# A change to a kernel

A Trainium2 kernel in Tile. Each change is traced through the code before it is run; then its result is given, and at the end why.

## The inputs

From the reference program:

~~~python
kernel_name = 'mk_xattn_seq_d1_seqx_r2_879c67'
_drawn_inputs = setup_inputs
def setup_inputs(seed: int=0):
    np.random.seed(seed)
    _w = jnp.asarray
    def _rec_inputs():
        import jax
        import jax.numpy as jnp
        _rk = jax.random.key(seed)
        x = 7.22e-05 + 1 * jax.random.normal(jax.random.fold_in(_rk, 1), (32, 256, 1024), jnp.float32)
        _lenS = 256 - jax.random.randint(jax.random.fold_in(_rk, 7), (32,), 0, max(1, 256 // 4) + 1, jnp.int32)
        _lenS2 = 256 - jax.random.randint(jax.random.fold_in(_rk, 8), (32,), 0, max(1, 256 // 4) + 1, jnp.int32)
        _ctx_2048P = jax.random.normal(jax.random.fold_in(_rk, 11), (32, 16, 1024), jnp.float32)
        _ctx_2048c = jax.random.dirichlet(jax.random.fold_in(_rk, 511), 0.3 * jnp.ones((16,), jnp.float32), (32, 256))
        _ctx_2048t = jnp.einsum('bsk,bkd->bsd', _ctx_2048c, _ctx_2048P)
        _ctx_2048t = _ctx_2048t * jax.lax.rsqrt(jnp.mean(jnp.square(_ctx_2048t)) + 1e-12) * 0.953939
        ctx_2048 = 4.13588e-05 + 0.999923 * (_ctx_2048t + 0.3 * jax.random.normal(jax.random.fold_in(_rk, 611), (32, 256, 1024), jnp.float32))
        return (x, ctx_2048)
    x, ctx_2048 = _rec_inputs()
    def _L0_xattn_setup():
        import jax, jax.numpy as jnp
        import numpy as np
        B, C, N = (8, 256, 1024)
        key = jax.random.key(seed)
        ks = jax.random.split(key, 7)
        s = 1.0 / np.sqrt(C)
        return {'x': jax.random.normal(ks[0], (B, C, N), dtype=jnp.float32), 'y': jax.random.normal(ks[1], (B, C, N), dtype=jnp.float32), 'w_qk': jax.random.normal(ks[2], (C, C), dtype=jnp.float32) * s, 'w_v': jax.random.normal(ks[3], (C, C), dtype=jnp.float32) * s, 'b_v': jax.random.normal(ks[4], (C,), dtype=jnp.float32) * s, 'w_t': jax.random.normal(ks[5], (C, C), dtype=jnp.float32) * s, 'b_t': jax.random.normal(ks[6], (C,), dtype=jnp.float32) * s}
    _L0_xattn_all = _L0_xattn_setup()
    _L0_xattn_in = {k: v for k, v in _L0_xattn_all.items() if k in ('w_qk', 'w_v', 'b_v', 'w_t', 'b_t')}
    del _L0_xattn_all
    return {'x': x, 'ctx_2048': ctx_2048, 'L0_xattn_w_qk': _L0_xattn_in['w_qk'], 'L0_xattn_w_v': _L0_xattn_in['w_v'], 'L0_xattn_b_v': _L0_xattn_in['b_v'], 'L0_xattn_w_t': _L0_xattn_in['w_t'], 'L0_xattn_b_t': _L0_xattn_in['b_t']}
def setup_inputs(seed=0):
    import zlib
    import numpy as np
    out = dict(_drawn_inputs(seed))
    spreads = {}
    factors = {}
    for name, (base, spread) in spreads.items():
        noise = np.random.default_rng([zlib.crc32(name.encode()), seed]).standard_normal(out[name].shape)
        drawn = base * np.exp(spread * noise) if base else spread * noise
        out[name] = jnp.asarray(drawn.astype(out[name].dtype))
    for name, factor in factors.items():
        out[name] = (out[name] * factor).astype(out[name].dtype)
    return out
~~~

## The kernel

This version passes the check below.

~~~python
from contextlib import ExitStack, nullcontext
import concourse.bass as bass
import concourse.tile as tile
from concourse import mybir
from concourse.bass import ts
from concourse.masks import make_identity
from concourse._compat import with_exitstack
F32 = mybir.dt.float32
F32R = mybir.dt.float32r
AF = mybir.ActivationFunctionType
ALU = mybir.AluOpType
AX = mybir.AxisListType
class Plan:
    SEEN = 0.06
    class Op:
        pass
    def __init__(self):
        self.ops, self.writer, self.readers = [], {}, {}
    def add(self, engine, busy, lag, reads, writes, trace, port=0.0, early=0.0):
        op = Plan.Op()
        op.at, op.engine, op.busy, op.lag, op.port, op.trace = len(self.ops), engine, busy, lag, port, trace
        op.early = early
        op.needs = {}
        def need(other):
            if other is not None and other is not op and not (other.engine == engine == "pe"):
                op.needs[other.at] = other
        for r in reads:
            need(self.writer.get(r))
            if r.startswith("bank"):
                for other in self.readers.get(r, ()):
                    if other.engine != engine:
                        need(other)
        for w in writes:
            need(self.writer.get(w))
            for other in self.readers.get(w, ()):
                need(other)
        for r in reads:
            self.readers.setdefault(r, []).append(op)
        for w in writes:
            self.writer[w] = op
            self.readers[w] = []
        self.ops.append(op)
    def order(self):
        ops = self.ops
        behind, before, last = {}, {}, None
        for op in ops:
            op.feeds = []
        for op in ops:
            for other in op.needs.values():
                other.feeds.append(op)
            if op.engine == "pe":
                if last is not None:
                    behind[last.at], before[op.at] = op, last
                last = op
        for op in reversed(ops):
            due = [f.due - op.busy - op.lag - self.SEEN for f in op.feeds]
            if op.at in behind:
                due.append(behind[op.at].due - op.busy)
            op.due = min(due, default=0.0) - op.early
        left = [len(op.needs) + (op.at in before) for op in ops]
        can = [0.0] * len(ops)
        free, ready, held, out = {}, {}, 0.0, []
        for op in ops:
            free.setdefault(op.engine, 0.0)
            if not left[op.at]:
                ready.setdefault(op.engine, []).append(op)
        while len(out) < len(ops):
            start, engine = min(
                (max(free[e], min(can[op.at] for op in some)), e) for e, some in ready.items() if some
            )
            within = start + self.LOOK
            op = min((o for o in ready[engine] if can[o.at] <= within), key=lambda o: (o.due, o.at))
            ready[engine].remove(op)
            t = max(free[engine], can[op.at])
            busy, done = op.busy, op.busy + op.lag
            if engine == "dve" and op.port and held > t:
                done = held - t + op.port
                busy, held = done, t + done
                free["pool"] = max(free["pool"], held)
            if engine == "pool" and op.port:
                held = t + op.port
            op.start = t
            free[engine] = t + busy
            out.append(op)
            nexts = [(f, t + done + self.SEEN) for f in op.feeds]
            if op.at in behind:
                nexts.append((behind[op.at], t + busy))
            for f, when in nexts:
                can[f.at] = max(can[f.at], when)
                left[f.at] -= 1
                if not left[f.at]:
                    ready.setdefault(f.engine, []).append(f)
        self.span = max(op.start + op.busy + op.lag for op in ops)
        return out
    def emit(self):
        best = None
        for look in (0.0, 0.15, 0.3):
            self.LOOK = look
            out = self.order()
            if best is None or self.span < best[0]:
                best = self.span, out
        self.span, out = best
        for op in out:
            op.trace()
SET_UP = (
    "G x0 x1 fH00 fH10 fH01 fH11 T fR00 fR10 fR01 fR11 Q fL00 fL10 fL01 fL11 y b"
)
FIRST = (
    "V0 V1^ E0 E1 W0^ W1^ E2 X A0 E3 A1 E4 A2 E5 A3 E6 A4 E7 A5 Y2 A6 k1 S Y3 A7 k0 v0 O"
)
STEADY = (
    "V1^ E0 E1 W0^ W1^ E2 X A0 E3 A1 E4 A2 E5 A3 E6 A4 E7 A5 Y2 A6 k1 S Y3 A7 k0 v0 O"
)
LAST = (
    "V1^ E0 E1 E2 A0 E3 A1 E4 A2 E5 A3 E6 A4 R E7 A5 A6 S a0 a1 D0 D1 F0 F1"
)
@with_exitstack
def kernel_body(
    ctx: ExitStack,
    tc: tile.TileContext,
    x: bass.AP,
    y: bass.AP,
    w_qk: bass.AP,
    w_v: bass.AP,
    b_v: bass.AP,
    w_t: bass.AP,
    b_t: bass.AP,
    out: bass.AP,
):
    nc = tc.nc
    B, C, N = x.shape
    P = 128
    KC = C // P
    NT = N // P
    MB = 512
    MH = N // MB
    HT = NT // 2
    EPS = 1e-7
    G32 = 32
    NG = P // G32
    NB = N // G32
    UP = 4096.0
    FORMS = 3
    HIGH, LOW, REST = range(FORMS)
    ORDER = (HIGH, REST, LOW)
    NY = 2
    NE = 3
    const = ctx.enter_context(tc.tile_pool(name="const", bufs=1))
    ps_m = ctx.enter_context(tc.tile_pool(name="ps_m", bufs=1, space=bass.MemoryType.PSUM))
    one = ctx.enter_context(tc.tile_pool(name="one", bufs=1))
    class InOrder:
        def __init__(self, engine):
            self.engine = engine
            self.last = None
        def __getattr__(self, name):
            def call(*args, **kwargs):
                behind = nullcontext() if self.last is None else tc.issue_after(self.last.ins)
                with behind:
                    self.last = getattr(self.engine, name)(*args, **kwargs)
                return self.last
            return call
    pe, dve, act, pool, sync = (InOrder(g) for g in (nc.tensor, nc.vector, nc.scalar, nc.gpsimd, nc.sync))
    plan = Plan()
    def on_pe(count, columns, reads, writes, trace):
        plan.add("pe", count * max(columns / 2400 + 1 / 75, 1 / 9), 0.163, reads, writes, trace)
    def on_act(columns, reads, writes, trace, more=0.0):
        plan.add("act", columns / 1200 + 0.1 + more, 0.09, reads, writes, trace)
    def on_dve(columns, reads, writes, trace):
        plan.add("dve", columns / 960 + 0.16, 0.0, reads, writes, trace)
    def dve_in_sbuf(columns, reads, writes, trace):
        busy = columns / 960 + 0.07
        plan.add("dve", busy, 0.0, reads, writes, trace, port=busy)
    def dve_small(busy, reads, writes, trace):
        plan.add("dve", busy, 0.0, reads, writes, trace)
    def on_pool(columns, reads, writes, trace):
        busy = columns * 2.25 / 1024 + 0.12
        plan.add("pool", busy, 0.0, reads, writes, trace, port=busy)
    def by_sync(landing, reads, writes, trace):
        plan.add("sync", 0.4, landing, reads, writes, trace)
    def by_act(landing, reads, writes, trace):
        plan.add("act", 0.4, landing, reads, writes, trace)
    def by_pool(landing, reads, writes, trace):
        plan.add("pool", 1.2, landing, reads, writes, trace)
    def value(v):
        return v.bitcast(F32)
    def flat(p):
        return p.rearrange("p h m -> p (h m)")
    def accumulate(into, from_):
        pool.dma_start(into, from_, accum_op=ALU.add)
    few = const.tile([P, P], F32, name="few")
    parts = const.tile([P, NB, NG + 1], F32, name="parts")
    sc = const.tile([P, NB, 1], F32, name="sc")
    ubias = const.tile([P, KC, 1], F32, name="ubias")
    xbias = const.tile([P, KC, 1], F32, name="xbias")
    gw, vw, tw = (const.tile([P, FORMS, KC, C], F32R, name=name) for name in ("gw", "vw", "tw"))
    xf = one.tile([P, FORMS, KC, N], F32R, name="xf")
    gf = one.tile([P, FORMS, KC, N], F32R, name="gf")
    uf = [one.tile([P, FORMS, HT * C], F32R, name=f"uf{q}") for q in range(MH)]
    yf = [one.tile([P, FORMS, KC, MB], F32R, name=f"yf{i}") for i in range(NY)]
    ef = [one.tile([P, FORMS, N], F32R, name=f"ef{i}") for i in range(NE)]
    xr = one.tile([P, KC, N], F32, name="xr")
    yr = [one.tile([P, KC, MB], F32, name=f"yr{i}") for i in range(NY)]
    xo = one.tile([P, KC, N], F32, name="xo")
    xe = one.tile([P, KC, N], F32, name="xe")
    z = one.tile([P, KC, N], F32, name="z")
    acc = one.tile([P, N], F32, name="acc")
    rc = one.tile([P, N], F32, name="rc")
    small = one.tile([P, 3, NT, 1], F32, name="small")
    wtb = one.tile([P, KC], F32, name="wtb")
    nbias = one.tile([P, KC, 1], F32, name="nbias")
    banks = ps_m.tile([P, 8, MB], F32, name="banks")
    def pair(j):
        return banks[:, 2 * j : 2 * j + 2]
    def in_pair(j):
        return [f"bank{2 * j}", f"bank{2 * j + 1}"]
    def matmul(into, lhs, rhs, start, stop):
        pe.matmul(into, lhs, rhs, start=start, stop=stop, skip_group_check=True)
    turn = [0, 1]
    def next_pair():
        j = turn.pop(0)
        turn.append(j)
        return j
    def load_y(q, direct=False):
        b, half = divmod(q, MH)
        s = q % NY
        f, r = yf[s], yr[s]
        name = {j: f"yf{s}{j}" for j in ORDER}
        from_ = y[b].rearrange("(k p) n -> p k n", p=P)[:, :, ts(half, MB)]
        by_sync(7.0, [], [f"yr{s}"], lambda: sync.dma_start(r, from_))
        on_act(N, [f"yr{s}"], [name[HIGH]], lambda: act.copy(f[:, HIGH], r))
        if direct:
            on_pool(
                N, [f"yr{s}", name[HIGH]], [name[REST]],
                lambda: pool.tensor_tensor(f[:, REST], r, value(f[:, HIGH]), ALU.subtract),
            )
        else:
            on_act(N, [name[HIGH]], [name[REST]], lambda: act.mul(f[:, REST], value(f[:, HIGH]), -1.0))
            by_pool(9.0, [name[REST]], [name[REST]], lambda: accumulate(f[:, REST], from_))
        on_act(N, [name[HIGH]], [name[LOW]], lambda: act.mul(f[:, LOW], value(f[:, HIGH]), 1.0 / UP))
        if direct:
            on_pool(
                N, [name[LOW], name[REST]], [name[LOW]],
                lambda: pool.tensor_tensor(f[:, LOW], value(f[:, LOW]), value(f[:, REST]), ALU.add),
            )
        else:
            by_pool(
                8.0, [name[LOW], name[REST]], [name[LOW]],
                lambda: accumulate(value(f[:, LOW]), value(f[:, REST])),
            )
    def x_names(j, k, halves=range(MH)):
        return [f"xf{j}{k}{h}" for h in halves]
    def load_x(b):
        for k in range(KC):
            def of(k=k):
                raw = [f"xr{k}{h}" for h in range(MH)]
                by_sync(6.0, [], raw, lambda: sync.dma_start(xr[:, k], x[b, ts(k, P)]))
                on_act(N, raw, x_names(HIGH, k), lambda: act.copy(xf[:, HIGH, k], xr[:, k]))
                on_pool(
                    N, raw + x_names(HIGH, k), x_names(REST, k),
                    lambda: pool.tensor_tensor(xf[:, REST, k], xr[:, k], value(xf[:, HIGH, k]), ALU.subtract),
                )
                on_act(
                    N, x_names(HIGH, k), x_names(LOW, k),
                    lambda: act.mul(xf[:, LOW, k], value(xf[:, HIGH, k]), 1.0 / UP),
                )
                by_pool(
                    9.0, x_names(LOW, k) + x_names(REST, k), x_names(LOW, k),
                    lambda: accumulate(value(xf[:, LOW, k]), value(xf[:, REST, k])),
                )
            of()
    def channels(j_pair, w, w_name, i, first=True, j_order=ORDER):
        both = pair(j_pair)
        for h in range(MH):
            for j in j_order:
                def of(h=h, j=j):
                    for k in range(KC):
                        matmul(
                            both[:, h], w[:, j, k, ts(i, P)], xf[:, j, k, ts(h, MB)],
                            first and j == j_order[0] and k == 0, j == j_order[-1] and k == KC - 1,
                        )
                on_pe(
                    KC, MB, [f"{w_name}{j}{k}" for k in range(KC)] + [f"xf{j}{k}{h}" for k in range(KC)],
                    [in_pair(j_pair)[h]], of,
                )
    def right(j_pair, forms, names):
        p, at = flat(pair(j_pair)), in_pair(j_pair)
        on_act(N, at, names[0], lambda: act.mul(forms[0], p, 1.0 / UP))
        on_dve(
            N, at + names[0], names[1],
            lambda: dve.scalar_tensor_tensor(forms[1], value(forms[0]), -UP, p, ALU.mult, ALU.add),
        )
        on_dve(
            N, at + names[1], names[2],
            lambda: dve.scalar_tensor_tensor(forms[2], p, 1.0 / UP, value(forms[1]), ALU.mult, ALU.subtract),
        )
    def key_forms(j_pair, i):
        right(j_pair, [gf[:, j, i] for j in range(FORMS)], [[f"gf{j}{i}"] for j in range(FORMS)])
    def keys(b, i):
        j = next_pair()
        channels(j, gw, "gw", i)
        key_forms(j, i)
    def values(b, q, j_pair):
        p = pair(j_pair)
        for t in range(HT):
            for j in ORDER:
                def of(t=t, j=j):
                    for k in range(KC):
                        matmul(
                            p[:, t // 2, ts(t % 2, C)], xf[:, j, k, ts(q * HT + t, P)], vw[:, j, k],
                            t % 2 == 0 and j == ORDER[0] and k == 0, j == ORDER[-1] and k == KC - 1,
                        )
                on_pe(
                    KC, C, [f"vw{j}"] + [f"xf{j}{k}{q}" for k in range(KC)], [in_pair(j_pair)[t // 2]], of
                )
        right(j_pair, [uf[q][:, j] for j in range(FORMS)], [[f"uf{q}{j}"] for j in range(FORMS)])
    def straight(b, c, j_pair):
        channels(j_pair, tw, "tw", c)
        p = flat(pair(j_pair))
        on_act(
            N, in_pair(j_pair) + ["bias"], [f"xe{c}"],
            lambda: act.activation(xe[:, c], p, AF.Identity, bias=xbias[:, c], scale=1.0),
        )
    def energy(b, n):
        jp = next_pair()
        s, e = (b * MH + n // HT) % NY, n % NE
        both, at, f = pair(jp), in_pair(jp), ef[n % NE]
        for h in range(MH):
            for j in ORDER:
                def of(h=h, j=j):
                    for k in range(KC):
                        matmul(
                            both[:, h], yf[s][:, j, k, ts(n % HT, P)], gf[:, j, k, ts(h, MB)],
                            j == ORDER[0] and k == 0, j == ORDER[-1] and k == KC - 1,
                        )
                on_pe(KC, MB, [f"yf{s}{j}"] + [f"gf{j}{k}" for k in range(KC)], [at[h]], of)
        p = flat(both)
        low, rs, ri = (small[:, i, n] for i in range(3))
        nm = {i: f"small{i}{n}" for i in range(3)}
        names = {j: [f"ef{e}{j}{h}" for h in range(MH)] for j in ORDER}
        on_dve(N, at, [nm[0]], lambda: dve.tensor_reduce(low, p, AX.X, ALU.min))
        on_act(
            N, at + [nm[0]], at + [nm[1]],
            lambda: act.activation(p, p, AF.Exp, bias=low, scale=-1.0, accum_out=rs), more=0.193,
        )
        dve_small(0.18, [nm[1]], [nm[2]], lambda: dve.reciprocal(ri, rs))
        def halves(h):
            ph, to, a = both[:, h], f[:, :, ts(h, MB)], acc[:, ts(h, MB)]
            high, rest = names[HIGH][h], names[REST][h]
            on_act(MB, [at[h], nm[2]], [high], lambda: act.mul(to[:, HIGH], ph, ri))
            on_dve(
                MB, [at[h], nm[2], high], [rest],
                lambda: dve.scalar_tensor_tensor(
                    to[:, REST], ph, ri, value(to[:, HIGH]), ALU.mult, ALU.subtract
                ),
            )
            if n == 0:
                on_dve(MB, [at[h], nm[2]], [f"acc{h}"], lambda: dve.tensor_scalar(a, ph, ri, None, ALU.mult))
            else:
                on_dve(
                    MB, [at[h], nm[2], f"acc{h}"], [f"acc{h}"],
                    lambda: dve.scalar_tensor_tensor(a, ph, ri, a, ALU.mult, ALU.add),
                )
        for h in range(MH):
            halves(h)
        on_act(N, names[HIGH], names[LOW], lambda: act.mul(f[:, LOW], value(f[:, HIGH]), 1.0 / UP))
        on_pool(
            N, names[LOW] + names[REST], names[LOW],
            lambda: pool.tensor_tensor(f[:, LOW], value(f[:, LOW]), value(f[:, REST]), ALU.add),
        )
    def attention(b, n, channels_=range(KC)):
        u, f = uf[n // HT][:, :, ts(n % HT, C)], ef[n % NE]
        steps = [(j, c, h) for j in ORDER for c in channels_ for h in range(MH)]
        if len(channels_) == 1:
            steps = [(j, c, h) for c in channels_ for h in range(MH) for j in ORDER]
        for j, c, h in steps:
            on_pe(
                1, MB, [f"uf{n // HT}{j}", f"ef{n % NE}{j}{h}"], [in_pair(2 + c)[h]],
                lambda j=j, c=c, h=h: matmul(
                    pair(2 + c)[:, h], u[:, j, ts(c, P)], f[:, j, ts(h, MB)],
                    n == 0 and j == ORDER[0], n == NT - 1 and j == ORDER[-1],
                ),
            )
    def sums(b):
        dve_small(
            1.235, ["acc0", "acc1"], ["parts"],
            lambda: dve.tensor_reduce(
                parts[:, :, 0], acc.rearrange("p (j r) -> p j r", r=G32), AX.X, ALU.add, apply_transpose=True
            ),
        )
        s = sc[:, :, 0]
        def moved(out_, in_):
            dve.tensor_reduce(out_, in_.unsqueeze(2), AX.X, ALU.add)
        def small_ops():
            for a in range(1, NG):
                moved(parts[:G32, :, a], parts[ts(a, G32), :, 0])
            dve.tensor_reduce(s[:G32], parts[:G32], AX.X, ALU.add)
            dve.reciprocal(s[:G32], s[:G32])
            moved(s[G32 : 2 * G32], s[:G32])
            moved(s[2 * G32 :], s[: 2 * G32])
        dve_small(1.4, ["parts"], ["sc", "parts"], small_ops)
        dve_small(
            1.25, ["sc"], ["rc"],
            lambda: dve.transpose(rc.rearrange("p (j r) -> p j r", r=G32), sc.to_broadcast([P, NB, G32])),
        )
    def finish(b):
        for c in range(KC):
            def of(c=c):
                p = flat(pair(2 + c))
                on_dve(
                    N, in_pair(2 + c) + ["rc", "bias"], [f"z{c}"],
                    lambda: dve.scalar_tensor_tensor(z[:, c], p, ubias[:, c], rc, ALU.add, ALU.mult),
                )
                on_pool(
                    N, [f"z{c}", f"xe{c}"], [f"z{c}"],
                    lambda: pool.tensor_tensor(z[:, c], z[:, c], xe[:, c], ALU.add),
                )
                on_act(N, [f"z{c}"], [f"z{c}"], lambda: act.activation(z[:, c], z[:, c], AF.Relu))
                by_sync(6.0, [], [f"xo{c}"], lambda: sync.dma_start(xo[:, c], x[b, ts(c, P)]))
                on_pool(
                    N, [f"z{c}", f"xo{c}"], [f"z{c}"],
                    lambda: pool.tensor_tensor(z[:, c], z[:, c], xo[:, c], ALU.add),
                )
                by_sync(2.6, [f"z{c}"], [f"stored{c}"], lambda: sync.dma_start(out[b, ts(c, P)], z[:, c]))
            of()
    def ready_end(b):
        for c in range(KC):
            def of(c=c):
                by_sync(6.0, [], [f"xo{c}"], lambda: sync.dma_start(xo[:, c], x[b, ts(c, P)]))
                on_act(
                    N, [f"xo{c}", "bias"], [f"xo{c}"],
                    lambda: act.activation(xo[:, c], xo[:, c], AF.Identity, bias=xbias[:, c], scale=1.0),
                )
            of()
    def divided(c):
        for h in range(MH):
            def of(c=c, h=h):
                p = pair(2 + c)[:, h]
                on_dve(
                    MB, [in_pair(2 + c)[h], "rc", "bias"], [in_pair(2 + c)[h]],
                    lambda: dve.scalar_tensor_tensor(p, p, ubias[:, c], rc[:, ts(h, MB)], ALU.add, ALU.mult),
                )
            of()
    def end(b, c):
        p = pair(2 + c)
        for h in range(MH):
            cuts = [(0, MB)] if (c, h) != (KC - 1, MH - 1) else [(0, MB // 2), (MB // 2, MB)]
            for lo, hi in cuts:
                for j in ORDER:
                    def of(h=h, j=j, lo=lo, hi=hi):
                        for k in range(KC):
                            matmul(
                                p[:, h, lo:hi], tw[:, j, k, ts(c, P)], xf[:, j, k, h * MB + lo : h * MB + hi],
                                False, j == ORDER[-1] and k == KC - 1,
                            )
                    on_pe(
                        KC, hi - lo, [f"tw{j}{k}" for k in range(KC)] + [f"xf{j}{k}{h}" for k in range(KC)],
                        [in_pair(2 + c)[h]], of,
                    )
                def piece(h=h, lo=lo, hi=hi):
                    at = slice(h * MB + lo, h * MB + hi)
                    on_dve(
                        hi - lo, [in_pair(2 + c)[h], f"xo{c}", "bias", f"stored{c}"], [f"z{c}{h}{lo}"],
                        lambda: dve.scalar_tensor_tensor(
                            z[:, c, at], p[:, h, lo:hi], nbias[:, c], xo[:, c, at], ALU.max, ALU.add
                        ),
                    )
                    by_sync(
                        2.1, [f"z{c}{h}{lo}"], [],
                        lambda: sync.dma_start(out[b, ts(c, P), at], z[:, c, at]),
                    )
                piece()
    stage = z.rearrange("p k n -> p (k n)")
    work = xe.rearrange("p k n -> p (k n)")
    def two(j):
        return stage[:, 2 * j * C : 2 * (j + 1) * C].rearrange("p (k c) -> p k c", k=KC)
    wqk, wv, wt = two(0), two(1), two(2)
    ident = two(3)[:, 0, :P]
    bt = two(3)[:, 0, P : P + KC].rearrange("p (k o) -> p k o", o=1)
    bv = two(3)[:, 1]
    wtT = acc[:, : KC * C]
    IN_Z = ["z0", "z1"]
    for k, (by, dma) in enumerate(((by_sync, sync), (by_act, act))):
        by(2.9, [], [f"wqk{k}"], lambda k=k, dma=dma: dma.dma_start(wqk[:, k], w_qk[ts(k, P)]))
    for h in range(MH):
        for k, (by, dma) in enumerate(((by_sync, sync), (by_act, act))):
            by(
                3.9 + h, [], [f"xr{k}{h}"],
                lambda k=k, h=h, dma=dma: dma.dma_start(xr[:, k, ts(h, MB)], x[0, ts(k, P), ts(h, MB)]),
            )
    by_sync(6.0, [], ["wt"], lambda: sync.dma_start(wt, w_t.rearrange("(k p) c -> p k c", p=P)))
    by_act(6.0, [], ["wv"], lambda: act.dma_start(wv, w_v.rearrange("(k p) c -> p k c", p=P)))
    plan.add("dve", 0.2, 0.0, [], ["few"], lambda: dve.memset(few, 0.0))
    plan.add("dve", 0.2, 0.0, [], ["parts"], lambda: dve.memset(parts[:, :, NG], EPS))
    plan.add("pool", 0.6, 0.0, [], ["ident"], lambda: make_identity(nc, ident))
    def fp32_on_pe(count, columns, reads, writes, trace):
        plan.add("pe", count * (columns * 4 / 2400 - 0.08), 0.163, reads, writes, trace)
    fp32_on_pe(
        5, P, ["few"], ["bank7"],
        lambda: [pe.matmul(banks[:, 7, :P], few, few, start=True, stop=True) for _ in range(5)],
    )
    def square(bank, left, right, reads, writes):
        for i in range(KC):
            def of(i=i):
                for k in range(KC):
                    matmul(
                        banks[:, bank, ts(i, C)], left[:, k, ts(i, P)], right[:, k],
                        i == 0 and k == 0, k == KC - 1,
                    )
            fp32_on_pe(KC, C, reads, [writes[i], f"bank{bank}"], of)
    def weights(to, name, bank, by, d, d_name, parts_):
        for i in range(parts_):
            n = KC * C // parts_
            at = slice(i * n, (i + 1) * n)
            p, dd = banks[:, bank, at], d[:, at]
            high, low, rest = (to[:, j].rearrange("p k c -> p (k c)")[:, at] for j in range(FORMS))
            ks = [i] if parts_ > 1 else range(KC)
            names = {j: [f"{name}{j}{k}" for k in ks] for j in range(FORMS)}
            from_ = [f"{name}in{k}" for k in ks] + [f"bank{bank}"]
            def of(p=p, dd=dd, high=high, low=low, rest=rest, n=n, names=names, from_=from_, i=i):
                on_act(n, from_, names[HIGH], lambda: act.mul(high, p, by))
                on_dve(
                    n, from_ + names[HIGH] + ["xe0"], [f"{d_name}{i}"],
                    lambda: dve.scalar_tensor_tensor(dd, p, by, value(high), ALU.mult, ALU.subtract),
                )
                dve_in_sbuf(
                    n // 2, [f"{d_name}{i}", "xe0"], names[LOW],
                    lambda: dve.tensor_scalar(low, dd, UP, None, ALU.mult),
                )
                on_dve(
                    n, from_ + names[LOW], names[REST],
                    lambda: dve.scalar_tensor_tensor(rest, p, by, value(low), ALU.mult, ALU.subtract),
                )
            of()
    def first_x(h):
        at = ts(h, MB)
        for k in range(KC):
            def of(k=k):
                high, low, rest = (xf[:, j, k, at] for j in range(FORMS))
                raw, (nh, nl, nr) = xr[:, k, at], (x_names(j, k, (h,)) for j in range(FORMS))
                on_act(MB, [f"xr{k}{h}"], nh, lambda: act.copy(high, raw))
                add = dve_in_sbuf if k == 0 else on_pool
                on = dve if k == 0 else pool
                add(
                    MB, [f"xr{k}{h}"] + nh, nr,
                    lambda: on.tensor_tensor(rest, raw, value(high), ALU.subtract),
                )
                dve_in_sbuf(
                    MB, nh + nr, nl,
                    lambda: dve.scalar_tensor_tensor(
                        low, value(high), 1.0 / UP, value(rest), ALU.mult, ALU.add
                    ),
                )
            of()
    done = {}
    def first_keys(j, k, h):
        done[h] = done.get(h, 0) + 1
        start, stop = done[h] == 1, done[h] == FORMS * KC
        def of():
            for i in range(KC):
                matmul(pair(i)[:, h], gw[:, j, k, ts(i, P)], xf[:, j, k, ts(h, MB)], start, stop)
        on_pe(KC, MB, [f"gw{j}{k}", f"xf{j}{k}{h}"], [f"bank{2 * i + h}" for i in range(KC)], of)
        if all(done.get(g) == FORMS * KC for g in range(MH)):
            for i in range(KC):
                key_forms(i, i)
    def turned():
        def of():
            for i in range(KC):
                for k in range(KC):
                    pe.transpose(banks[:, 5, i * C + k * P : i * C + (k + 1) * P], wt[:, k, ts(i, P)], ident)
        plan.add("pe", 0.6, 0.163, ["wt", "ident", "z1"], ["bank5"], of)
        on_act(KC * C, ["bank5"], ["wtT"], lambda: act.copy(wtT, banks[:, 5]))
        high, low, rest = (tw[:, j].rearrange("p k c -> p (k c)") for j in range(FORMS))
        d = work[:, N : N + KC * C]
        names = [[f"tw{j}{k}" for k in range(KC)] for j in range(FORMS)]
        on_act(KC * C, ["wtT", "acc0", "acc1"], names[HIGH], lambda: act.copy(high, wtT))
        on_pool(
            KC * C, ["wtT", "acc0", "acc1", "xe1"] + names[HIGH], ["twd"],
            lambda: pool.tensor_tensor(d, wtT, value(high), ALU.subtract),
        )
        on_act(KC * C, ["twd", "xe1"], names[LOW], lambda: act.mul(low, d, UP))
        on_pool(
            KC * C, ["wtT", "acc0", "acc1"] + names[LOW], names[REST],
            lambda: pool.tensor_tensor(rest, wtT, value(low), ALU.subtract),
        )
    def value_weights():
        square(
            6, wv, wtT.rearrange("p (k c) -> p k c", k=KC), ["wv", "z0", "wtT", "acc0", "acc1"],
            [f"vwin{i}" for i in range(KC)],
        )
        weights(vw, "vw", 6, -UP, work[:, KC * C : 2 * KC * C], "vwd", 1)
    def biases():
        by_sync(7.0, [], ["bv"], lambda: sync.dma_start(bv, b_v.rearrange("(o c) -> o c", o=1).to_broadcast([P, C])))
        by_sync(7.0, [], ["bt"], lambda: sync.dma_start(bt, b_t.rearrange("(k p o) -> p k o", p=P, o=1)))
        product = work[:, N + KC * C :].rearrange("p (k c) -> p k c", k=KC)
        def of():
            dve.tensor_tensor(product, wt, bv.unsqueeze(1).to_broadcast([P, KC, C]), ALU.mult)
            dve.tensor_reduce(wtb, product, AX.X, ALU.add)
            dve.tensor_scalar(ubias[:, :, 0], wtb, EPS, None, ALU.mult)
            dve.tensor_tensor(xbias[:, :, 0], bt[:, :, 0], wtb, ALU.subtract)
            dve.tensor_scalar(nbias[:, :, 0], xbias[:, :, 0], -1.0, None, ALU.mult)
        plan.add("dve", 2.0, 0.0, ["wt", "bv", "bt", "z1", "xe1"], ["bias"], of)
    def set_up(token):
        if token == "G":
            square(4, wqk, wqk, ["wqk0", "wqk1", "z0"], [f"gwin{i}" for i in range(KC)])
            weights(gw, "gw", 4, -UP, work[:, : KC * C], "gwd", KC)
        elif token == "T":
            turned()
        elif token == "Q":
            value_weights()
        elif token == "b":
            biases()
        elif token[0] == "x":
            first_x(int(token[1]))
        elif token[0] == "f":
            first_keys("HLR".index(token[1]), int(token[2]), int(token[3]))
        elif token == "y":
            load_y(0, direct=True)
            load_y(1)
    upper = [3, 2]
    def high_pair():
        j = upper.pop(0)
        upper.append(j)
        return j
    def do(b, token):
        kind, free = token[0], token.endswith("^")
        n = int(token[1]) if len(token) > 1 else 0
        more = b + 1 < B
        if kind == "E":
            energy(b, n)
        elif kind == "A":
            attention(b, n)
        elif kind == "a":
            attention(b, NT - 1, (n,))
        elif kind == "V":
            values(b, n, high_pair() if free else next_pair())
        elif kind == "W":
            straight(b, n, high_pair() if free else next_pair())
        elif kind == "S":
            sums(b)
        elif kind == "O":
            finish(b)
        elif kind == "R":
            ready_end(b)
        elif kind == "D":
            divided(n)
        elif kind == "F":
            end(b, n)
        elif kind == "Y":
            if 2 * b + n < MH * B:
                load_y(2 * b + n)
        elif kind == "X":
            load_x(b + 1)
        elif kind == "k":
            keys(b + 1, n)
        elif kind == "v":
            values(b + 1, n, next_pair())
        else:
            raise ValueError(token)
    for token in SET_UP.split():
        set_up(token)
    for b in range(B):
        for token in (FIRST if b == 0 else LAST if b == B - 1 else STEADY).split():
            do(b, token)
    plan.emit()
_INS = [
    "x", "ctx_2048", "L0_xattn_w_qk", "L0_xattn_w_v", "L0_xattn_b_v", "L0_xattn_w_t", "L0_xattn_b_t",
]
_OUTS = [((32, 256, 1024), "float32")]
def kernel(**inputs):
    import numpy as _np
    import concourse.bacc as _bacc
    import concourse.tile as _tile
    from concourse import mybir as _mybir
    from concourse.bass_utils import run_bass_kernel_spmd as _run
    nc = _bacc.Bacc("TRN2", target_bir_lowering=False, num_devices=1)
    arrays, args = {}, []
    for name in _INS:
        a = _np.ascontiguousarray(inputs[name])
        arrays[f"in_{name}_dram"] = a
        args.append(nc.dram_tensor(f"in_{name}_dram", a.shape, _mybir.dt.from_np(a.dtype), kind="ExternalInput").ap())
    for i, (shape, dtype) in enumerate(_OUTS):
        dt = _mybir.dt.from_np(_np.dtype(dtype))
        args.append(nc.dram_tensor(f"out_{i}_dram", shape, dt, kind="ExternalOutput").ap())
    with _tile.TileContext(nc) as tc:
        kernel_body(tc, *args)
    r = _run(nc, [arrays], core_ids=[0])
    got = tuple(r.results[0][f"out_{i}_dram"] for i in range(len(_OUTS)))
    return got[0]
~~~

## The check

Each version is built for the chip and then run in the instruction-level simulator with its race detector on. The run must end, and the outputs must be finite and agree with the reference within bounds. A version can fail by a data race, a semaphore race, a deadlock, NaN or inf, wrong values, a read of memory that it has not written, or a refusal by the build. The simulator fills memory that was never written with NaN and refuses most reads of bytes that still belong to an earlier tile. Tile gives a tile its slot at its first write; tiles of one tag take their slots in the order in which the code first writes them, while other ready work may be reordered; a deadlock over slots is found when the kernel is built.

## Change 1, to the kernel above

~~~diff
--- before.py
+++ after.py
@@ -11,7 +11,7 @@
 ALU = mybir.AluOpType
 AX = mybir.AxisListType
 class Plan:
-    SEEN = 0.06
+    SEEN = 0.1
     class Op:
         pass
     def __init__(self):
@@ -103,16 +103,19 @@
         for op in out:
             op.trace()
 SET_UP = (
-    "G x0 x1 fH00 fH10 fH01 fH11 T fR00 fR10 fR01 fR11 Q fL00 fL10 fL01 fL11 y b"
+    "x1 x0 G fH00 T b fH10 fL10 fR00 fH11 fR11 Q fR10 fH01 fL00 y fL11 fL01 fR01"
 )
 FIRST = (
-    "V0 V1^ E0 E1 W0^ W1^ E2 X A0 E3 A1 E4 A2 E5 A3 E6 A4 E7 A5 Y2 A6 k1 S Y3 A7 k0 v0 O"
+    "V0^ W1 E0 E1^ V1 E2 W0^ E3 A0 A1 E4 E5 A2 A3 E6 A4 E7 X A5 A6 k1 Y2 S A7 Y3 k0 O v0"
 )
 STEADY = (
-    "V1^ E0 E1 W0^ W1^ E2 X A0 E3 A1 E4 A2 E5 A3 E6 A4 E7 A5 Y2 A6 k1 S Y3 A7 k0 v0 O"
+    "W1^ E0^ E1 V1^ E2 W0^ E3 Y2 A0 A1 E4 E5 A2 A3 E6 X A4 E7 Y3 A5 S k1 A6 A7 k0 O v0"
+)
+BEFORE = (
+    "E0^ E1 W1^ E2 V1^ W0^ E3 A0 A1 E4 E5 A2 A3 X E6 E7 A4 S A5 A6 k1 A7 Y2 Y3 k0 O v0"
 )
 LAST = (
-    "V1^ E0 E1 E2 A0 E3 A1 E4 A2 E5 A3 E6 A4 R E7 A5 A6 S a0 a1 D0 D1 F0 F1"
+    "V1^ E0 E1^ E2 E3 A0 A1 E4 E5 A2 A3 R E6 E7 A4 A5 A6 W0 a0 S G0 a1 D1 F1"
 )
 @with_exitstack
 def kernel_body(
@@ -144,7 +147,7 @@
     HIGH, LOW, REST = range(FORMS)
     ORDER = (HIGH, REST, LOW)
     NY = 2
-    NE = 3
+    NE = 4
     const = ctx.enter_context(tc.tile_pool(name="const", bufs=1))
     ps_m = ctx.enter_context(tc.tile_pool(name="ps_m", bufs=1, space=bass.MemoryType.PSUM))
     one = ctx.enter_context(tc.tile_pool(name="one", bufs=1))
@@ -175,10 +178,10 @@
     def on_pool(columns, reads, writes, trace):
         busy = columns * 2.25 / 1024 + 0.12
         plan.add("pool", busy, 0.0, reads, writes, trace, port=busy)
-    def by_sync(landing, reads, writes, trace):
-        plan.add("sync", 0.4, landing, reads, writes, trace)
-    def by_act(landing, reads, writes, trace):
-        plan.add("act", 0.4, landing, reads, writes, trace)
+    def by_sync(landing, reads, writes, trace, early=0.0):
+        plan.add("sync", 0.4, landing, reads, writes, trace, early=early)
+    def by_act(landing, reads, writes, trace, early=0.0):
+        plan.add("act", 0.4, landing, reads, writes, trace, early=early)
     def by_pool(landing, reads, writes, trace):
         plan.add("pool", 1.2, landing, reads, writes, trace)
     def value(v):
@@ -199,8 +202,8 @@
     yf = [one.tile([P, FORMS, KC, MB], F32R, name=f"yf{i}") for i in range(NY)]
     ef = [one.tile([P, FORMS, N], F32R, name=f"ef{i}") for i in range(NE)]
     xr = one.tile([P, KC, N], F32, name="xr")
-    yr = [one.tile([P, KC, MB], F32, name=f"yr{i}") for i in range(NY)]
-    xo = one.tile([P, KC, N], F32, name="xo")
+    yr = one.tile([P, KC, MB], F32, name="yr")
+    xo = one.tile([P, N], F32, name="xo")
     xe = one.tile([P, KC, N], F32, name="xe")
     z = one.tile([P, KC, N], F32, name="z")
     acc = one.tile([P, N], F32, name="acc")
@@ -223,14 +226,14 @@
     def load_y(q, direct=False):
         b, half = divmod(q, MH)
         s = q % NY
-        f, r = yf[s], yr[s]
+        f, r = yf[s], yr
         name = {j: f"yf{s}{j}" for j in ORDER}
         from_ = y[b].rearrange("(k p) n -> p k n", p=P)[:, :, ts(half, MB)]
-        by_sync(7.0, [], [f"yr{s}"], lambda: sync.dma_start(r, from_))
-        on_act(N, [f"yr{s}"], [name[HIGH]], lambda: act.copy(f[:, HIGH], r))
+        by_sync(7.0, [], ["yr"], lambda: sync.dma_start(r, from_))
+        on_act(N, ["yr"], [name[HIGH]], lambda: act.copy(f[:, HIGH], r))
         if direct:
             on_pool(
-                N, [f"yr{s}", name[HIGH]], [name[REST]],
+                N, ["yr", name[HIGH]], [name[REST]],
                 lambda: pool.tensor_tensor(f[:, REST], r, value(f[:, HIGH]), ALU.subtract),
             )
         else:
@@ -310,7 +313,7 @@
                             t % 2 == 0 and j == ORDER[0] and k == 0, j == ORDER[-1] and k == KC - 1,
                         )
                 on_pe(
-                    KC, C, [f"vw{j}"] + [f"xf{j}{k}{q}" for k in range(KC)], [in_pair(j_pair)[t // 2]], of
+                    KC, C, [f"vw{j}{k}" for k in range(KC)] + [f"xf{j}{k}{q}" for k in range(KC)], [in_pair(j_pair)[t // 2]], of
                 )
         right(j_pair, [uf[q][:, j] for j in range(FORMS)], [[f"uf{q}{j}"] for j in range(FORMS)])
     def straight(b, c, j_pair):
@@ -320,8 +323,7 @@
             N, in_pair(j_pair) + ["bias"], [f"xe{c}"],
             lambda: act.activation(xe[:, c], p, AF.Identity, bias=xbias[:, c], scale=1.0),
         )
-    def energy(b, n):
-        jp = next_pair()
+    def energy(b, n, jp):
         s, e = (b * MH + n // HT) % NY, n % NE
         both, at, f = pair(jp), in_pair(jp), ef[n % NE]
         for h in range(MH):
@@ -415,22 +417,20 @@
                     lambda: pool.tensor_tensor(z[:, c], z[:, c], xe[:, c], ALU.add),
                 )
                 on_act(N, [f"z{c}"], [f"z{c}"], lambda: act.activation(z[:, c], z[:, c], AF.Relu))
-                by_sync(6.0, [], [f"xo{c}"], lambda: sync.dma_start(xo[:, c], x[b, ts(c, P)]))
+                by_sync(6.0, [], ["xo"], lambda: sync.dma_start(xo, x[b, ts(c, P)]))
                 on_pool(
-                    N, [f"z{c}", f"xo{c}"], [f"z{c}"],
-                    lambda: pool.tensor_tensor(z[:, c], z[:, c], xo[:, c], ALU.add),
+                    N, [f"z{c}", "xo"], [f"z{c}"],
+                    lambda: pool.tensor_tensor(z[:, c], z[:, c], xo, ALU.add),
                 )
                 by_sync(2.6, [f"z{c}"], [f"stored{c}"], lambda: sync.dma_start(out[b, ts(c, P)], z[:, c]))
             of()
     def ready_end(b):
-        for c in range(KC):
-            def of(c=c):
-                by_sync(6.0, [], [f"xo{c}"], lambda: sync.dma_start(xo[:, c], x[b, ts(c, P)]))
-                on_act(
-                    N, [f"xo{c}", "bias"], [f"xo{c}"],
-                    lambda: act.activation(xo[:, c], xo[:, c], AF.Identity, bias=xbias[:, c], scale=1.0),
-                )
-            of()
+        c = KC - 1
+        raw = [f"xr{c}{h}" for h in range(MH)]
+        on_act(
+            N, raw + ["bias"], raw,
+            lambda: act.activation(xr[:, c], xr[:, c], AF.Identity, bias=xbias[:, c], scale=1.0),
+        )
     def divided(c):
         for h in range(MH):
             def of(c=c, h=h):
@@ -439,6 +439,26 @@
                     MB, [in_pair(2 + c)[h], "rc", "bias"], [in_pair(2 + c)[h]],
                     lambda: dve.scalar_tensor_tensor(p, p, ubias[:, c], rc[:, ts(h, MB)], ALU.add, ALU.mult),
                 )
+            of()
+    def beside(b, c):
+        for h in range(MH):
+            def of(h=h):
+                at = ts(h, MB)
+                p, zh = pair(2 + c)[:, h], z[:, c, at]
+                piece = f"z{c}{h}"
+                on_dve(
+                    MB, [in_pair(2 + c)[h], "rc", "bias", f"stored{c}"], [piece],
+                    lambda: dve.scalar_tensor_tensor(zh, p, ubias[:, c], rc[:, at], ALU.add, ALU.mult),
+                )
+                on_pool(
+                    MB, [piece, f"xe{c}"], [piece],
+                    lambda: pool.tensor_tensor(zh, zh, xe[:, c, at], ALU.add),
+                )
+                dve_in_sbuf(
+                    MB, [piece, f"xr{c}{h}"], [piece],
+                    lambda: dve.scalar_tensor_tensor(zh, zh, 0.0, xr[:, c, at], ALU.max, ALU.add),
+                )
+                by_sync(2.1, [piece], [], lambda: sync.dma_start(out[b, ts(c, P), at], zh))
             of()
     def end(b, c):
         p = pair(2 + c)
@@ -459,9 +479,9 @@
                 def piece(h=h, lo=lo, hi=hi):
                     at = slice(h * MB + lo, h * MB + hi)
                     on_dve(
-                        hi - lo, [in_pair(2 + c)[h], f"xo{c}", "bias", f"stored{c}"], [f"z{c}{h}{lo}"],
+                        hi - lo, [in_pair(2 + c)[h], f"xr{c}{h}", "bias", f"stored{c}"], [f"z{c}{h}{lo}"],
                         lambda: dve.scalar_tensor_tensor(
-                            z[:, c, at], p[:, h, lo:hi], nbias[:, c], xo[:, c, at], ALU.max, ALU.add
+                            z[:, c, at], p[:, h, lo:hi], nbias[:, c], xr[:, c, at], ALU.max, ALU.add
                         ),
                     )
                     by_sync(
@@ -480,15 +500,16 @@
     wtT = acc[:, : KC * C]
     IN_Z = ["z0", "z1"]
     for k, (by, dma) in enumerate(((by_sync, sync), (by_act, act))):
-        by(2.9, [], [f"wqk{k}"], lambda k=k, dma=dma: dma.dma_start(wqk[:, k], w_qk[ts(k, P)]))
+        by(2.9, [], [f"wqk{k}"], lambda k=k, dma=dma: dma.dma_start(wqk[:, k], w_qk[ts(k, P)]), early=50.0)
     for h in range(MH):
         for k, (by, dma) in enumerate(((by_sync, sync), (by_act, act))):
             by(
                 3.9 + h, [], [f"xr{k}{h}"],
                 lambda k=k, h=h, dma=dma: dma.dma_start(xr[:, k, ts(h, MB)], x[0, ts(k, P), ts(h, MB)]),
+                early=40.0 - 10 * h,
             )
-    by_sync(6.0, [], ["wt"], lambda: sync.dma_start(wt, w_t.rearrange("(k p) c -> p k c", p=P)))
-    by_act(6.0, [], ["wv"], lambda: act.dma_start(wv, w_v.rearrange("(k p) c -> p k c", p=P)))
+    by_sync(6.0, [], ["wt"], lambda: sync.dma_start(wt, w_t.rearrange("(k p) c -> p k c", p=P)), early=25.0)
+    by_act(6.0, [], ["wv"], lambda: act.dma_start(wv, w_v.rearrange("(k p) c -> p k c", p=P)), early=25.0)
     plan.add("dve", 0.2, 0.0, [], ["few"], lambda: dve.memset(few, 0.0))
     plan.add("dve", 0.2, 0.0, [], ["parts"], lambda: dve.memset(parts[:, :, NG], EPS))
     plan.add("pool", 0.6, 0.0, [], ["ident"], lambda: make_identity(nc, ident))
@@ -503,31 +524,27 @@
             def of(i=i):
                 for k in range(KC):
                     matmul(
-                        banks[:, bank, ts(i, C)], left[:, k, ts(i, P)], right[:, k],
-                        i == 0 and k == 0, k == KC - 1,
+                        banks[:, bank + i, :C], left[:, k, ts(i, P)], right[:, k], k == 0, k == KC - 1
                     )
-            fp32_on_pe(KC, C, reads, [writes[i], f"bank{bank}"], of)
-    def weights(to, name, bank, by, d, d_name, parts_):
-        for i in range(parts_):
-            n = KC * C // parts_
-            at = slice(i * n, (i + 1) * n)
-            p, dd = banks[:, bank, at], d[:, at]
-            high, low, rest = (to[:, j].rearrange("p k c -> p (k c)")[:, at] for j in range(FORMS))
-            ks = [i] if parts_ > 1 else range(KC)
-            names = {j: [f"{name}{j}{k}" for k in ks] for j in range(FORMS)}
-            from_ = [f"{name}in{k}" for k in ks] + [f"bank{bank}"]
-            def of(p=p, dd=dd, high=high, low=low, rest=rest, n=n, names=names, from_=from_, i=i):
-                on_act(n, from_, names[HIGH], lambda: act.mul(high, p, by))
+            fp32_on_pe(KC, C, reads, [writes[i], f"bank{bank + i}"], of)
+    def weights(to, name, bank, by, d, d_name):
+        for i in range(KC):
+            def of(i=i):
+                p, dd = banks[:, bank + i, :C], d[:, ts(i, C)]
+                high, low, rest = (to[:, j, i] for j in range(FORMS))
+                names = [[f"{name}{j}{i}"] for j in range(FORMS)]
+                from_ = [f"{name}in{i}", f"bank{bank + i}"]
+                on_act(C, from_, names[HIGH], lambda: act.mul(high, p, by))
                 on_dve(
-                    n, from_ + names[HIGH] + ["xe0"], [f"{d_name}{i}"],
+                    C, from_ + names[HIGH] + ["xe0"], [f"{d_name}{i}"],
                     lambda: dve.scalar_tensor_tensor(dd, p, by, value(high), ALU.mult, ALU.subtract),
                 )
                 dve_in_sbuf(
-                    n // 2, [f"{d_name}{i}", "xe0"], names[LOW],
+                    C // 2, [f"{d_name}{i}", "xe0"], names[LOW],
                     lambda: dve.tensor_scalar(low, dd, UP, None, ALU.mult),
                 )
                 on_dve(
-                    n, from_ + names[LOW], names[REST],
+                    C, from_ + names[LOW], names[REST],
                     lambda: dve.scalar_tensor_tensor(rest, p, by, value(low), ALU.mult, ALU.subtract),
                 )
             of()
@@ -537,7 +554,12 @@
             def of(k=k):
                 high, low, rest = (xf[:, j, k, at] for j in range(FORMS))
                 raw, (nh, nl, nr) = xr[:, k, at], (x_names(j, k, (h,)) for j in range(FORMS))
-                on_act(MB, [f"xr{k}{h}"], nh, lambda: act.copy(high, raw))
+                if k == 0:
+                    on_act(MB, [f"xr{k}{h}"], nh, lambda: act.copy(high, raw))
+                elif h == 0:
+                    dve_in_sbuf(MB // 2, [f"xr{k}{h}"], nh, lambda: dve.tensor_copy(high, raw))
+                else:
+                    on_pool(MB // 2, [f"xr{k}{h}"], nh, lambda: pool.tensor_copy(high, raw))
                 add = dve_in_sbuf if k == 0 else on_pool
                 on = dve if k == 0 else pool
                 add(
@@ -566,9 +588,9 @@
         def of():
             for i in range(KC):
                 for k in range(KC):
-                    pe.transpose(banks[:, 5, i * C + k * P : i * C + (k + 1) * P], wt[:, k, ts(i, P)], ident)
-        plan.add("pe", 0.6, 0.163, ["wt", "ident", "z1"], ["bank5"], of)
-        on_act(KC * C, ["bank5"], ["wtT"], lambda: act.copy(wtT, banks[:, 5]))
+                    pe.transpose(banks[:, 7, i * C + k * P : i * C + (k + 1) * P], wt[:, k, ts(i, P)], ident)
+        plan.add("pe", 0.6, 0.163, ["wt", "ident", "z1"], ["bank7"], of)
+        on_act(KC * C, ["bank7"], ["wtT"], lambda: act.copy(wtT, banks[:, 7]))
         high, low, rest = (tw[:, j].rearrange("p k c -> p (k c)") for j in range(FORMS))
         d = work[:, N : N + KC * C]
         names = [[f"tw{j}{k}" for k in range(KC)] for j in range(FORMS)]
@@ -587,7 +609,7 @@
             6, wv, wtT.rearrange("p (k c) -> p k c", k=KC), ["wv", "z0", "wtT", "acc0", "acc1"],
             [f"vwin{i}" for i in range(KC)],
         )
-        weights(vw, "vw", 6, -UP, work[:, KC * C : 2 * KC * C], "vwd", 1)
+        weights(vw, "vw", 6, -UP, work[:, KC * C : 2 * KC * C], "vwd")
     def biases():
         by_sync(7.0, [], ["bv"], lambda: sync.dma_start(bv, b_v.rearrange("(o c) -> o c", o=1).to_broadcast([P, C])))
         by_sync(7.0, [], ["bt"], lambda: sync.dma_start(bt, b_t.rearrange("(k p o) -> p k o", p=P, o=1)))
@@ -602,7 +624,7 @@
     def set_up(token):
         if token == "G":
             square(4, wqk, wqk, ["wqk0", "wqk1", "z0"], [f"gwin{i}" for i in range(KC)])
-            weights(gw, "gw", 4, -UP, work[:, : KC * C], "gwd", KC)
+            weights(gw, "gw", 4, -UP, work[:, : KC * C], "gwd")
         elif token == "T":
             turned()
         elif token == "Q":
@@ -626,7 +648,7 @@
         n = int(token[1]) if len(token) > 1 else 0
         more = b + 1 < B
         if kind == "E":
-            energy(b, n)
+            energy(b, n, high_pair() if free else next_pair())
         elif kind == "A":
             attention(b, n)
         elif kind == "a":
@@ -643,6 +665,8 @@
             ready_end(b)
         elif kind == "D":
             divided(n)
+        elif kind == "G":
+            beside(b, n)
         elif kind == "F":
             end(b, n)
         elif kind == "Y":
@@ -659,7 +683,7 @@
     for token in SET_UP.split():
         set_up(token)
     for b in range(B):
-        for token in (FIRST if b == 0 else LAST if b == B - 1 else STEADY).split():
+        for token in (FIRST if b == 0 else LAST if b == B - 1 else BEFORE if b == B - 2 else STEADY).split():
             do(b, token)
     plan.emit()
 _INS = [
~~~

### Trace

1. Hunks in order.
   - `SEEN`: cost constant.
   - Token strings reordered; `BEFORE` added for batch 30.
   - `NE` 3→4: `ef` ring.
   - `early` arguments: due times only.
   - `yr`: two tiles to one. `xo`: [P,KC,N] to [P,N].
   - `values` reads `vw{j}{k}`.
   - `energy` takes `jp`, possibly from `high_pair()` (pairs 2, 3).
   - `finish` uses the single `xo`; `ready_end` works on `xr[:, 1]`; new `beside`; `end` reads `xr`.
   - `square`/`weights`: one bank per row block, banks 4,5 and 6,7.
   - `first_x`: `tensor_copy` on DVE or Pool for k=1.
   - `turned`: bank 5 to bank 7.
   - `do`: `G` kind, `BEFORE` dispatch.

2. How the order arises. `Plan.add` only links an op to earlier-added ops, and PE ops chain in added order, so all edges point backwards and the graph has no cycle. `order()` appends an op only when `left` is 0, so the traced order respects every named hazard. Changing `SEEN` or `early` picks another legal order. Semaphores are derived from real accesses in that order, so a fault needs a missing name or a wrong token order.

3. Does `first_keys` still open and close each group once? Half 0 tokens: fH00, fH10, fL10, fR00, fR10, fL00, six. Half 1: fH11, fR11, fH01, fL11, fL01, fR01, six. All (form,k) pairs appear. `start` falls on fH00 and fH11, `stop` on fL00 and fR01, in banks 0,2 and 1,3. `key_forms` is added after fR01, the last one, with everything accumulated.

4. Setup banks. `square(4)` writes banks 4 and 5 with `k == 0` starting each; reads are `banks[:, bank + i, :C]`, named `bank4`, `bank5`. The warm-up matmul and the transposes use bank 7; `wtT` is copied from it and read name `bank7` is registered. `Q` writes banks 6 and 7: could it overwrite the transpose before the copy? Its write of `bank7` needs that bank's readers, and it reads `wtT` too. V0^ takes pair 3 (banks 6,7) and waits for the `weights` readers. The Trainium skill's PSUM page says `first_mm` clears a whole bank; each `square` group owns its bank, so no open sum is touched.

5. Weight names. `weights` writes `gw{j}{i}` and `vw{j}{i}` into `to[:, j, i]`, [P,256], for `gw` the same block as the former flattened slice. `values` reads `vw{j}0` and `vw{j}1`, both written by `Q` before V0. Loop closures run inside `of(i=i)`, so `p`, `dd`, `names` are per block.

6. Scratch in `z`, `xe`, `acc`. gwd occupies xe columns 0:512, vwd 512:1024, both with read name `xe0`; twd 1024:1536 and `product` 1536:2048 with `xe1`. W1 in FIRST comes early and writes `xe1`: it waits for the twd ops and for `bias`. W0 waits for the `xe0` readers. `b` before Q uses `bv`, `bt` in z1, disjoint from wv in z0. `acc0` is first written by E0 after the ops that read wtT.

7. `first_x` copies. For k=1,h=0 DVE copies `xr` to `xf` HIGH, for h=1 Pool does, then Pool subtracts. All operands are SBUF, legal for both. Does HIGH remain rounded to float32r? The output dtype is F32R as it was for the `act.copy`, and DVE and Pool arithmetic already write F32R forms elsewhere. The printed lines give no sign that a copy converts differently; a small risk remains.

8. `ef` ring of 4. FIRST: E0–E3 fill slots 0–3, then A0 A1 precede E4 E5 (slots 0,1), A2 A3 precede E6 E7 (slots 2,3). STEADY, BEFORE and LAST keep that relation: E6 always follows A2, E7 follows A3. The next batch's E0 is added after A4 has read slot 0.

9. High pairs in energy. Every `^` token stands before A0 in all four strings. FIRST: V0→3, E1→2, W0→3, then A0 opens banks 4–7 with `n == 0` and `j == ORDER[0]`. Energy's exp in place and the `halves` reads are named by bank, so the next PE write waits. In batch 1 W1^ and E0^ reuse pairs that `finish(0)` reads; O is added earlier. LAST's W0 has no `^`, so it goes to pair 0 or 1 while pairs 2, 3 accumulate.

10. Reuse across batches. Y2 (slot 0) stands after E3 and Y3 (slot 1) after E7 in FIRST, STEADY and BEFORE. The single `yr` is rewritten only after its readers: name `yr` covers the act copy and, for direct, the Pool subtract. X overwrites `xf` after V1, W1 and W0 in all three strings. k1, k0 write `gf` after E7. v0 rewrites uf0 after A3; V1 rewrites uf1 after the prior A7 and before A4. S follows E7 and precedes the next E0, so `acc` is complete. `xo` for c=1 waits for the Pool add of c=0.

11. The last batch. X in BEFORE (b=30) loads x[31] into `xr`, names `xr00..xr11`, and nothing reloads it. `ready_end` rewrites `xr[:, 1]` in place after the HIGH copy and REST subtract that read it. `end(31, 1)` computes max(p, -xbias) + x + xbias, which equals relu(p + xbias) + x. `xf` k=0,1 is still batch 31 for F1.

12. `beside(31, 0)`: z = (p + ubias)·rc, then + xe0 (W0, bias included), then max with 0, + raw x from `xr[:, 0]`. That is the chain in `finish`. Its piece names `z00`, `z01` differ from `z0`: could it write z before batch 30's store? It reads `stored0`, whose writer is that store, itself behind all z0 ops. Channel 1 goes a1, D1, F1: D1 writes PSUM by DVE and F1 adds with start False. The PSUM page says DVE writes leave the bits alone, and a1 left them set in banks 6,7.

13. Space per partition, bytes. const: 512+640+128+8+8+18432 = 19728. xf, gf, uf, yf: 4·24576 = 98304. ef: 49152. xr 8192, yr 4096, xo 4096, xe 8192, z 8192, acc 4096, rc 4096, small ones 112. Total 208256 against about 208 KiB: about 4,500 spare, and padding adds roughly 100. It fits unless hidden constants are large.

14. Forecast. No order, name or bank fault was found. The riskiest new access is `beside` writing `z[:, 0]`, closed by its read of `stored0`. What remains are the F32R copies and the narrow space margin. The version should pass.

Verdict before the run: it passes the check (chance of passing: 86 in 100).

### Result

The version passed the check. It also gave the right result on a Trainium2 chip.

## Why change 1 passed

A near version read memory that it had not written, or went out of bounds:

~~~text
RuntimeError: Attempt to read data for sbuf tensor vw_70 (id: 12) accessed memory that's uninitialized
~~~

From that version to this one (the hunks that bear on the fault; 12 others are left out):

~~~diff
--- before.py
+++ after.py
@@ -104,14 +104,17 @@
             op.trace()
 SET_UP = (
-    "x1 G fH11 x0 T fL11 fH01 fR00 fH10 fL01 fR10 Q fR11 fH00 b fL10 y fL00 fR01"
+    "x1 x0 G fH00 T b fH10 fL10 fR00 fH11 fR11 Q fR10 fH01 fL00 y fL11 fL01 fR01"
 )
 FIRST = (
-    "V1^ V0 W0^ E0 E1 W1^ E2 A0 E3 A1 A2 E4 E5 A3 E6 A4 E7 Y3 A5 Y2 S X A6 k0 A7 O k1 v0"
+    "V0^ W1 E0 E1^ V1 E2 W0^ E3 A0 A1 E4 E5 A2 A3 E6 A4 E7 X A5 A6 k1 Y2 S A7 Y3 k0 O v0"
 )
 STEADY = (
-    "W1^ E0 E1 V1^ W0^ X E2 A0 E3 A1 A2 E4 E5 A3 E6 A4 E7 A5 A6 S k1 A7 k0 Y2 Y3 v0 O"
+    "W1^ E0^ E1 V1^ E2 W0^ E3 Y2 A0 A1 E4 E5 A2 A3 E6 X A4 E7 Y3 A5 S k1 A6 A7 k0 O v0"
+)
+BEFORE = (
+    "E0^ E1 W1^ E2 V1^ W0^ E3 A0 A1 E4 E5 A2 A3 X E6 E7 A4 S A5 A6 k1 A7 Y2 Y3 k0 O v0"
 )
 LAST = (
-    "E0 E1 V1^ E2 A0 E3 A1 E4 A2 A3 E5 E6 A4 E7 A5 S A6 a0 a1 W0 D1 R F1 G0"
+    "V1^ E0 E1^ E2 E3 A0 A1 E4 E5 A2 A3 R E6 E7 A4 A5 A6 W0 a0 S G0 a1 D1 F1"
 )
 @with_exitstack
@@ -311,5 +314,5 @@
                         )
                 on_pe(
-                    KC, C, [f"vw{j}"] + [f"xf{j}{k}{q}" for k in range(KC)], [in_pair(j_pair)[t // 2]], of
+                    KC, C, [f"vw{j}{k}" for k in range(KC)] + [f"xf{j}{k}{q}" for k in range(KC)], [in_pair(j_pair)[t // 2]], of
                 )
         right(j_pair, [uf[q][:, j] for j in range(FORMS)], [[f"uf{q}{j}"] for j in range(FORMS)])
~~~

The weak spot is that `Plan` orders only by names, so a read name nobody writes gives no edge. `weights` writes `f"{name}{j}{i}"`, such as `vw01`. The near version's `values` read `f"vw{j}"`, which has no writer. This version reads `[f"vw{j}{k}" for k in range(KC)]`, so each value matmul waits for both blocks.

In the near version V1^ came first, on pair 3. Its first matmuls write bank 6, so of the work that makes `vw` they wait only for that bank's readers, the block 0 conversions. They read both blocks of `vw[:, j, k]`, while block 1 is made from bank 7. Traced too early, they meet unwritten bytes, as "sbuf tensor vw_70 ... uninitialized" says; that block 1 was the one is likely, since no instruction is named. V0^ here takes the same pair and would have the same gap without the new names.

The original kernel also read `vw{j}`. There both blocks lay in bank 6, so V1^ waited for all readers. V0 on pair 0 waited only for `key_forms`, behind the last f tokens, and was likely safe by planned timing alone.

The rule comes from the code and the message.

The trace in hindsight. Step 5 decided it: it matched written and read `vw` names and placed the `Q` token before V0. It did not say that the old name had no writer, and step 4's bank wait alone covers only block 0 for the first bank 6 matmuls. The recounts agree: six first-key tokens per half, 208256 bytes against about 208 KiB, about 4,500 spare. The result settles step 7's doubt over the F32R copies on DVE and Pool, and step 13's doubt over hidden constants and padding. Both rested partly on unprinted builder behaviour. The values reaching the output through `beside` and `end` are also confirmed, in the simulator and on the chip.

To carry over. When a hand-written planner orders instructions by string names, and a change splits a buffer's production over more banks or reorders tokens, check that every read name has a writer of exactly that spelling. A shared bank may have been supplying the missing edge.
